# Pacing the indirect DMAs that build and read the node map on the GpSimd queue

A Trainium2 kernel in raw Bass, reviewed for correctness before it was run.

## The reference

~~~python
import numpy as np
import jax
import jax.numpy as jnp
def _softmax(x, axis=-1):
    return jax.nn.softmax(x, axis=axis)
def _gelu(x):
    return jax.nn.gelu(x, approximate=True)
def _silu(x):
    return jax.nn.silu(x)
def _sigmoid(x):
    return jax.nn.sigmoid(x)
def _layernorm(x, axis=-1, eps=1e-05):
    m = jnp.mean(x, axis=axis, keepdims=True)
    v = jnp.var(x, axis=axis, keepdims=True)
    return (x - m) / jnp.sqrt(v + eps)
def _scatter_add(tgt, idx, src, axis=0):
    return tgt.at[idx].add(src)
def _segment_sum(src, seg, n):
    return jax.ops.segment_sum(src, seg, n)
kernel_name = 'mk_gnn_resnorm_d4_gnn_r32_adcf17'
def setup_inputs(seed: int=0):
    np.random.seed(seed)
    _w = jnp.asarray
    def _rec_inputs():
        import jax
        import jax.numpy as jnp
        _gk = jax.random.key(seed)
        x = -0.000202 + 1 * jax.random.normal(jax.random.fold_in(_gk, 1), (50000, 128), jnp.float32)
        src = jax.random.randint(jax.random.fold_in(_gk, 2), (25000,), 0, 50000, jnp.int32)
        dst = jnp.minimum((50000 * jax.random.uniform(jax.random.fold_in(_gk, 3), (25000,)) ** 2.0).astype(jnp.int32), 49999)
        _o = jnp.argsort(dst, stable=True)
        src = src[_o]
        dst = dst[_o]
        edge_attr_32 = 0.000196303 + 1.00016 * jax.random.normal(jax.random.fold_in(_gk, 11), (25000, 32), jnp.float32)
        edge_attr_64 = 0.000133148 + 1.00009 * jax.random.normal(jax.random.fold_in(_gk, 12), (25000, 64), jnp.float32)
        edge_weight = jax.random.uniform(jax.random.fold_in(_gk, 14), (25000,), jnp.float32, 0.0, 0.999999)
        return (x, src, dst, edge_attr_32, edge_attr_64, edge_weight)
    x, src, dst, edge_attr_32, edge_attr_64, edge_weight = _rec_inputs()
    def _L0_gnn_setup():
        import jax, jax.numpy as jnp
        import numpy as np
        N = 50000
        E = 18750
        D = 128
        H = 4
        C = D // H
        NEG_SLOPE = 0.2
        LN_EPS = 1e-05
        key = jax.random.key(seed)
        ks = jax.random.split(key, 6)
        s = 1.0 / np.sqrt(D)
        x = jax.random.normal(ks[0], (N, D), jnp.float32)
        edge_index = jax.random.randint(ks[1], (2, E), 0, N, dtype=jnp.int64)
        W = jax.random.normal(ks[2], (D, H * C), jnp.float32) * s
        att_src = jax.random.normal(ks[3], (H, C), jnp.float32) * s
        att_dst = jax.random.normal(ks[4], (H, C), jnp.float32) * s
        bias = jnp.zeros((H * C,), jnp.float32)
        gamma = jnp.ones((D,), jnp.float32)
        beta = jnp.zeros((D,), jnp.float32)
        return {'x': x, 'edge_index': edge_index, 'W': W, 'att_src': att_src, 'att_dst': att_dst, 'bias': bias, 'gamma': gamma, 'beta': beta}
    _L0_gnn_all = _L0_gnn_setup()
    _L0_gnn_in = {k: v for k, v in _L0_gnn_all.items() if k in ('W', 'att_src', 'att_dst', 'bias', 'gamma', 'beta')}
    del _L0_gnn_all
    def _L1_gnn_setup():
        import jax, jax.numpy as jnp
        import numpy as np
        N_NODES = 625
        N_EDGES = 20000
        NODE_DIM = 128
        HIDDEN = 128
        NUM_LAYERS = 3
        key = jax.random.key(seed)
        ks = jax.random.split(key, 6)
        x = jax.random.normal(ks[0], (N_NODES, NODE_DIM), dtype=jnp.float32)
        edge_index = jax.random.randint(ks[1], (2, N_EDGES), 0, N_NODES, dtype=jnp.int64)
        s = 1.0 / np.sqrt(NODE_DIM)
        W_in = jax.random.uniform(ks[2], (NODE_DIM, HIDDEN), jnp.float32, -s, s)
        b_in = jax.random.uniform(ks[3], (HIDDEN,), jnp.float32, -s, s)
        sh = 1.0 / np.sqrt(HIDDEN)
        Ws = jax.random.uniform(ks[4], (NUM_LAYERS, HIDDEN, HIDDEN), jnp.float32, -sh, sh)
        bs = jax.random.uniform(ks[5], (NUM_LAYERS, HIDDEN), jnp.float32, -sh, sh)
        return {'x': x, 'edge_index': edge_index, 'W_in': W_in, 'b_in': b_in, 'Ws': Ws, 'bs': bs}
    _L1_gnn_all = _L1_gnn_setup()
    _L1_gnn_in = {k: v for k, v in _L1_gnn_all.items() if k in ('W_in', 'b_in', 'Ws', 'bs')}
    del _L1_gnn_all
    def _L2_gnn_setup():
        import jax, jax.numpy as jnp
        import numpy as np
        import math
        N_NODES = 50000
        N_EDGES = 25000
        D = 128
        H = 8
        HD = D // H
        ED = 32
        key = jax.random.key(seed)
        ks = jax.random.split(key, 16)
        s = 1.0 / math.sqrt(D)
        se = 1.0 / math.sqrt(ED)
        return {'x': jax.random.normal(ks[0], (N_NODES, D), jnp.float32), 'edge_index': jax.random.randint(ks[1], (2, N_EDGES), 0, N_NODES, jnp.int64), 'edge_attr': jax.random.normal(ks[2], (N_EDGES, ED), jnp.float32), 'Wq': jax.random.normal(ks[3], (D, D), jnp.float32) * s, 'bq': jnp.zeros((D,), jnp.float32), 'Wk': jax.random.normal(ks[4], (D, D), jnp.float32) * s, 'bk': jnp.zeros((D,), jnp.float32), 'Wv': jax.random.normal(ks[5], (D, D), jnp.float32) * s, 'bv': jnp.zeros((D,), jnp.float32), 'We': jax.random.normal(ks[6], (ED, H), jnp.float32) * se, 'be': jnp.zeros((H,), jnp.float32), 'Wo': jax.random.normal(ks[7], (D, D), jnp.float32) * s, 'bo': jnp.zeros((D,), jnp.float32), 'gamma': jnp.ones((D,), jnp.float32), 'beta': jnp.zeros((D,), jnp.float32)}
    _L2_gnn_all = _L2_gnn_setup()
    _L2_gnn_in = {k: v for k, v in _L2_gnn_all.items() if k in ('Wq', 'bq', 'Wk', 'bk', 'Wv', 'bv', 'We', 'be', 'Wo', 'bo', 'gamma', 'beta')}
    del _L2_gnn_all
    def _L3_gnn_setup():
        import jax, jax.numpy as jnp
        import numpy as np
        N = 3125
        E = 50000
        IN = 128
        H = 4
        C = 32
        ED = 64
        def _forward(x, edge_weight, edge_attr, Wq, Wk, Wv, We, gate, bias, src, dst):
            n = x.shape[0]
            q_s = (x @ Wq).reshape(n, H, C).sum(-1)
            k_s = (x @ Wk).reshape(n, H, C).sum(-1)
            v = (x @ Wv).reshape(n, H, C)
            e_s = edge_attr @ We.reshape(ED, H, C).sum(-1)
            inv_sqrt_c = 1.0 / jnp.sqrt(jnp.asarray(C, x.dtype))
            alpha = (q_s[dst] + k_s[src] + e_s) * inv_sqrt_c
            alpha = alpha + gate[None, :] * edge_weight[:, None]
            alpha = jnp.where(alpha >= 0, alpha, 0.2 * alpha)
            amax = jax.ops.segment_max(alpha, dst, num_segments=n)
            amax = jnp.where(jnp.isfinite(amax), amax, 0.0)
            ex = jnp.exp(alpha - amax[dst])
            denom = jax.ops.segment_sum(ex, dst, num_segments=n)
            attn = ex / (denom[dst] + 1e-16)
            msg = v[src] * attn[:, :, None]
            out = jax.ops.segment_sum(msg, dst, num_segments=n)
            return out.reshape(n, H * C) + bias
        key = jax.random.key(seed)
        ks = jax.random.split(key, 9)
        x = jax.random.normal(ks[0], (N, IN), jnp.float32)
        edge_index = jax.random.randint(ks[1], (2, E), 0, N, dtype=jnp.int32)
        edge_weight = jax.random.uniform(ks[2], (E,), jnp.float32)
        edge_attr = jax.random.normal(ks[3], (E, ED), jnp.float32)
        sq = float(np.sqrt(2.0 / (IN + H * C)))
        se = float(np.sqrt(2.0 / (ED + H * C)))
        Wq = jax.random.normal(ks[4], (IN, H * C), jnp.float32) * sq
        Wk = jax.random.normal(ks[5], (IN, H * C), jnp.float32) * sq
        Wv = jax.random.normal(ks[6], (IN, H * C), jnp.float32) * sq
        We = jax.random.normal(ks[7], (ED, H * C), jnp.float32) * se
        gate = jnp.ones((H,), jnp.float32)
        bias = jnp.zeros((H * C,), jnp.float32)
        return {'x': x, 'edge_index': edge_index, 'edge_weight': edge_weight, 'edge_attr': edge_attr, 'Wq': Wq, 'Wk': Wk, 'Wv': Wv, 'We': We, 'gate': gate, 'bias': bias}
    _L3_gnn_all = _L3_gnn_setup()
    _L3_gnn_in = {k: v for k, v in _L3_gnn_all.items() if k in ('Wq', 'Wk', 'Wv', 'We', 'gate', 'bias')}
    del _L3_gnn_all
    return {'x': x, 'src': src, 'dst': dst, 'edge_attr_32': edge_attr_32, 'edge_attr_64': edge_attr_64, 'edge_weight': edge_weight, 'L0_gnn_W': _L0_gnn_in['W'], 'L0_gnn_att_src': _L0_gnn_in['att_src'], 'L0_gnn_att_dst': _L0_gnn_in['att_dst'], 'L0_gnn_bias': _L0_gnn_in['bias'], 'L0_gnn_gamma': _L0_gnn_in['gamma'], 'L0_gnn_beta': _L0_gnn_in['beta'], 'L1_gnn_W_in': _L1_gnn_in['W_in'], 'L1_gnn_b_in': _L1_gnn_in['b_in'], 'L1_gnn_Ws': _L1_gnn_in['Ws'], 'L1_gnn_bs': _L1_gnn_in['bs'], 'L2_gnn_Wq': _L2_gnn_in['Wq'], 'L2_gnn_bq': _L2_gnn_in['bq'], 'L2_gnn_Wk': _L2_gnn_in['Wk'], 'L2_gnn_bk': _L2_gnn_in['bk'], 'L2_gnn_Wv': _L2_gnn_in['Wv'], 'L2_gnn_bv': _L2_gnn_in['bv'], 'L2_gnn_We': _L2_gnn_in['We'], 'L2_gnn_be': _L2_gnn_in['be'], 'L2_gnn_Wo': _L2_gnn_in['Wo'], 'L2_gnn_bo': _L2_gnn_in['bo'], 'L2_gnn_gamma': _L2_gnn_in['gamma'], 'L2_gnn_beta': _L2_gnn_in['beta'], 'L3_gnn_Wq': _L3_gnn_in['Wq'], 'L3_gnn_Wk': _L3_gnn_in['Wk'], 'L3_gnn_Wv': _L3_gnn_in['Wv'], 'L3_gnn_We': _L3_gnn_in['We'], 'L3_gnn_gate': _L3_gnn_in['gate'], 'L3_gnn_bias': _L3_gnn_in['bias']}
def reference(x, src, dst, edge_attr_32, edge_attr_64, edge_weight, L0_gnn_W, L0_gnn_att_src, L0_gnn_att_dst, L0_gnn_bias, L0_gnn_gamma, L0_gnn_beta, L1_gnn_W_in, L1_gnn_b_in, L1_gnn_Ws, L1_gnn_bs, L2_gnn_Wq, L2_gnn_bq, L2_gnn_Wk, L2_gnn_bk, L2_gnn_Wv, L2_gnn_bv, L2_gnn_We, L2_gnn_be, L2_gnn_Wo, L2_gnn_bo, L2_gnn_gamma, L2_gnn_beta, L3_gnn_Wq, L3_gnn_Wk, L3_gnn_Wv, L3_gnn_We, L3_gnn_gate, L3_gnn_bias):
    import jax
    import jax.numpy as jnp
    def _L0_gnn_ref(x, edge_index, W, att_src, att_dst, bias, gamma, beta):
        import jax, jax.numpy as jnp
        import numpy as np
        N = 50000
        E = 18750
        D = 128
        H = 4
        C = D // H
        NEG_SLOPE = 0.2
        LN_EPS = 1e-05
        n = x.shape[0]
        h = (x @ W).reshape(n, H, C)
        loops = jnp.arange(n, dtype=edge_index.dtype)
        src = jnp.concatenate([edge_index[0], loops])
        dst = jnp.concatenate([edge_index[1], loops])
        a_src = jnp.einsum('nhc,hc->nh', h, att_src)
        a_dst = jnp.einsum('nhc,hc->nh', h, att_dst)
        e = jax.nn.leaky_relu(a_src[src] + a_dst[dst], NEG_SLOPE)
        m = jax.ops.segment_max(e, dst, num_segments=n)
        e = jnp.exp(e - m[dst])
        denom = jax.ops.segment_sum(e, dst, num_segments=n)
        alpha = e / (denom[dst] + 1e-16)
        msg = h[src] * alpha[:, :, None]
        out = jax.ops.segment_sum(msg, dst, num_segments=n).reshape(n, H * C) + bias
        f = jax.nn.gelu(out, approximate=False)
        mu = jnp.mean(f, axis=-1, keepdims=True)
        var = jnp.var(f, axis=-1, keepdims=True)
        f = (f - mu) / jnp.sqrt(var + LN_EPS) * gamma + beta
        return f + x
    def _L1_gnn_ref(x, edge_index, W_in, b_in, Ws, bs):
        import jax, jax.numpy as jnp
        import numpy as np
        N_NODES = 625
        N_EDGES = 20000
        NODE_DIM = 128
        HIDDEN = 128
        NUM_LAYERS = 3
        N = x.shape[0]
        loop = jnp.arange(N, dtype=edge_index.dtype)
        src = jnp.concatenate([edge_index[0], loop])
        dst = jnp.concatenate([edge_index[1], loop])
        deg = jax.ops.segment_sum(jnp.ones_like(dst, dtype=x.dtype), dst, num_segments=N)
        dis = jax.lax.rsqrt(jnp.where(deg > 0, deg, 1.0))
        norm = dis[src] * dis[dst]
        h = x @ W_in + b_in
        for i in range(Ws.shape[0]):
            xw = h @ Ws[i]
            msg = xw[src] * norm[:, None]
            agg = jax.ops.segment_sum(msg, dst, num_segments=N) + bs[i]
            h = jax.nn.relu(agg)
        return h
    def _L2_gnn_ref(x, edge_index, edge_attr, Wq, bq, Wk, bk, Wv, bv, We, be, Wo, bo, gamma, beta):
        import jax, jax.numpy as jnp
        import numpy as np
        import math
        N_NODES = 50000
        N_EDGES = 25000
        D = 128
        H = 8
        HD = D // H
        ED = 32
        n = x.shape[0]
        residual = x
        q = (x @ Wq + bq).reshape(n, H, HD)
        k = (x @ Wk + bk).reshape(n, H, HD)
        v = (x @ Wv + bv).reshape(n, H, HD)
        src = edge_index[0]
        dst = edge_index[1]
        score = jnp.einsum('ehd,ehd->eh', q[dst], k[src]) / math.sqrt(HD)
        score = score + edge_attr @ We + be
        m = jax.ops.segment_max(score, dst, num_segments=n)
        exp_s = jnp.exp(score - m[dst])
        ssum = jax.ops.segment_sum(exp_s, dst, num_segments=n)
        attn = exp_s / (ssum[dst] + 1e-08)
        msg = attn[..., None] * v[src]
        out = jax.ops.segment_sum(msg, dst, num_segments=n)
        out = out.reshape(n, D) @ Wo + bo
        h = out + residual
        mu = h.mean(-1, keepdims=True)
        var = ((h - mu) ** 2).mean(-1, keepdims=True)
        return (h - mu) / jnp.sqrt(var + 1e-05) * gamma + beta
    def _L3_gnn_ref(x, edge_index, edge_weight, edge_attr, Wq, Wk, Wv, We, gate, bias):
        import jax, jax.numpy as jnp
        import numpy as np
        N = 3125
        E = 50000
        IN = 128
        H = 4
        C = 32
        ED = 64
        def _forward(x, edge_weight, edge_attr, Wq, Wk, Wv, We, gate, bias, src, dst):
            n = x.shape[0]
            q_s = (x @ Wq).reshape(n, H, C).sum(-1)
            k_s = (x @ Wk).reshape(n, H, C).sum(-1)
            v = (x @ Wv).reshape(n, H, C)
            e_s = edge_attr @ We.reshape(ED, H, C).sum(-1)
            inv_sqrt_c = 1.0 / jnp.sqrt(jnp.asarray(C, x.dtype))
            alpha = (q_s[dst] + k_s[src] + e_s) * inv_sqrt_c
            alpha = alpha + gate[None, :] * edge_weight[:, None]
            alpha = jnp.where(alpha >= 0, alpha, 0.2 * alpha)
            amax = jax.ops.segment_max(alpha, dst, num_segments=n)
            amax = jnp.where(jnp.isfinite(amax), amax, 0.0)
            ex = jnp.exp(alpha - amax[dst])
            denom = jax.ops.segment_sum(ex, dst, num_segments=n)
            attn = ex / (denom[dst] + 1e-16)
            msg = v[src] * attn[:, :, None]
            out = jax.ops.segment_sum(msg, dst, num_segments=n)
            return out.reshape(n, H * C) + bias
        src, dst = (edge_index[0], edge_index[1])
        return _forward(x, edge_weight, edge_attr, Wq, Wk, Wv, We, gate, bias, src, dst)
    edge_index = jnp.stack([src, dst])
    x = _layernorm(x + _L0_gnn_ref(x, edge_index, L0_gnn_W, L0_gnn_att_src, L0_gnn_att_dst, L0_gnn_bias, L0_gnn_gamma, L0_gnn_beta), axis=-1)
    x = _layernorm(x + _L1_gnn_ref(x, edge_index, L1_gnn_W_in, L1_gnn_b_in, L1_gnn_Ws, L1_gnn_bs), axis=-1)
    x = _layernorm(x + _L2_gnn_ref(x, edge_index, edge_attr_32, L2_gnn_Wq, L2_gnn_bq, L2_gnn_Wk, L2_gnn_bk, L2_gnn_Wv, L2_gnn_bv, L2_gnn_We, L2_gnn_be, L2_gnn_Wo, L2_gnn_bo, L2_gnn_gamma, L2_gnn_beta), axis=-1)
    x = _layernorm(x + _L3_gnn_ref(x, edge_index, edge_weight, edge_attr_64, L3_gnn_Wq, L3_gnn_Wk, L3_gnn_Wv, L3_gnn_We, L3_gnn_gate, L3_gnn_bias), axis=-1)
    return x
_drawn_inputs = setup_inputs
def setup_inputs(seed=0):
    import zlib
    import numpy as np
    out = dict(_drawn_inputs(seed))
    spreads = {'L0_gnn_bias': (0.0, 0.1),
     'L0_gnn_gamma': (1.0, 0.2),
     'L0_gnn_beta': (0.0, 0.1),
     'L2_gnn_bq': (0.0, 2.0),
     'L2_gnn_bk': (0.0, 2.0),
     'L2_gnn_bv': (0.0, 0.365),
     'L2_gnn_be': (0.0, 2.0),
     'L2_gnn_bo': (0.0, 0.1),
     'L2_gnn_gamma': (1.0, 0.2),
     'L2_gnn_beta': (0.0, 0.1),
     'L3_gnn_gate': (1.0, 0.6),
     'L3_gnn_bias': (0.0, 0.1)}
    factors = {'L0_gnn_att_dst': 2.708, 'L1_gnn_b_in': 8.0, 'L3_gnn_Wq': 2.899}
    for name, (base, spread) in spreads.items():
        noise = np.random.default_rng([zlib.crc32(name.encode()), seed]).standard_normal(out[name].shape)
        drawn = base * np.exp(spread * noise) if base else spread * noise
        out[name] = jnp.asarray(drawn.astype(out[name].dtype))
    for name, factor in factors.items():
        out[name] = (out[name] * factor).astype(out[name].dtype)
    return out
~~~

## The kernel before

This version passed the check below.

Parts that the change does not touch are left out, as marked.

~~~python
from contextlib import ExitStack
import concourse.bass as bass
from concourse import mybir
F32 = mybir.dt.float32
I32 = mybir.dt.int32
U32 = mybir.dt.uint32
ALU = mybir.AluOpType
ACT = mybir.ActivationFunctionType
AX = mybir.AxisListType
P = 128
D = 128
SUB = 4
CH = P * SUB
NODES, EDGES = 50000, 25000
EL = 5
N_CH = -(-NODES // (2 * CH))
E_IT = -(-EDGES // (CH * EL))
NT = N_CH * 2 * CH
ET = E_IT * EL * CH
TILES = ET // P
COLS = TILES + EL * SUB
HOP0_LAG, HOP4_LAG, HOP5_LAG = 171, 138, 137
FAR = 1000000
BIG = 3.0e38
EPS = 1e-5
ROOT = float(D) ** 0.5
MAGIC = 0x5f3759df
def build(nc, x, src, dst, ea32, ea64, ew, w, out):
    ctx = ExitStack()
    def sb(name, shape, dt=F32):
        return ctx.enter_context(nc.sbuf_tensor(name, shape, dt))
    def dram(name, shape, dt=F32):
        return nc.dram_tensor(name, shape, dt, kind="Internal").ap()
    sems, handles = {}, []
    def S(name):
        if name not in sems:
            if len(sems) == len(handles):
                handles.append(ctx.enter_context(nc.semaphore(f"signal_{len(handles)}")))
            sems[name] = handles[len(sems)]
        return sems[name]
    pool_dma = {n: ctx.enter_context(nc.semaphore(n)) for n in
                ["edges", "map_written", "map_read"] + [f"gathered{L}" for L in range(EL)] + [f"gcn{k}" for k in range(6)] + [f"scattered{L}" for L in range(EL)]}
    def new_phase():
        sems.clear()
    def all_meet():
        numbers = sorted(s.num for s in handles)
        assert numbers == list(range(numbers[0], numbers[0] + len(numbers)))
        nc.all_engine_barrier()
        nc.gpsimd.sem_clear(range(numbers[0], numbers[0] + len(numbers)))
        nc.all_engine_barrier()
    tables = [dram(f"table_{n}", [NT + ET, D]) for n in ("xw0", "xw1", "xw2", "x2", "x3")]
    x1_slots = dram("x1_slots", [ET, D])
    node_map = dram("node_map", [NT, 1], U32)
    pen_row = dram("pen_row", [1, ET])
    nst_row = dram("nst_row", [1, ET])
    cnt_row = dram("cnt_row", [1, ET])
    dis_row = dram("dis_row", [1, ET])
    ident = sb("ident", [P, P])
    ones = sb("ones", [1, P])
    eps = sb("eps", [P, 1])
    W0 = sb("W0", [P, D])
    WI0 = sb("WI0", [P, D])
    WS = [None, sb("WS1", [P, D]), sb("WS2", [P, D])]
    src_rep, dst_rep, self_rep = (sb(n, [P, D]) for n in ("src_rep", "dst_rep", "self_rep"))
    xw0_bias_row = sb("xw0_bias_row", [1, D])
    xw0_bias = sb("xw0_bias", [P, D])
    bias0_col = sb("bias0_col", [P, 1])
    h1_bias = sb("h1_bias", [P, 1])
    h2_bias = sb("h2_bias", [P, 1])
    bias0, gamma0, beta0 = (sb(n, [P, D]) for n in ("bias0", "gamma0", "beta0"))
    bs_row = [None, None, sb("bs_row2", [P, D])]
    bs_col = [sb(f"bs_col{i}", [P, 1]) for i in range(3)]
    Wq, Wk, Wv, Wo = (sb(n, [P, D]) for n in ("Wq", "Wk", "Wv", "Wo"))
    bq, bk, bv = (sb(n, [P, 1]) for n in ("bq", "bk", "bv"))
    bo, gamma2, beta2 = (sb(n, [P, D]) for n in ("bo", "gamma2", "beta2"))
    we2_rep = sb("we2_rep", [33, D])
    head_sum = sb("head_sum", [P, D])
    q3_rep, k3_rep, Wv3 = (sb(n, [P, D]) for n in ("q3_rep", "k3_rep", "Wv3"))
    we3_rep = sb("we3_rep", [65, D])
    bias3 = sb("bias3", [P, D])
    sel4, sel8 = sb("sel4", [P, 4]), sb("sel8", [P, 8])
    src_idx = sb("src_idx", [P, COLS], U32)
    dst_idx = sb("dst_idx", [P, COLS], U32)
    end_idx = sb("end_idx", [P, COLS], U32)
    slot_idx = sb("slot_idx", [P, COLS], U32)
    own_idx = sb("own_idx", [P, COLS], U32)
    slot_no = sb("slot_no", [P, COLS], U32)
    dis = sb("dis", [P, COLS])
    ps = ctx.enter_context(nc.psum_tensor("ps", [P, 8, CH], F32))
    def rows4(t):
        return t.rearrange("p (j f) -> p j f", j=SUB)
    def each_row(row):
        return row[:, None, :].to_broadcast([P, SUB, D])
    def by_row(cols, width=D):
        return cols[:, :, None].to_broadcast([P, cols.shape[1], width])
    with ExitStack() as tmp:
        def tb(name, shape, dt=F32):
            return tmp.enter_context(nc.sbuf_tensor(name, shape, dt))
        H = TILES // 2
        edge_i = tb("edge_i", [H, 2, 4, P], I32)
        edge_f = tb("edge_f", [H, 2, 4, P])
        mark = tb("mark", [H, 2, 5, P])
        att = tb("att", [P, 2, D])
        prod = tb("prod", [P, 4, D])
        sums = tb("sums", [P, 6, 4])
        Win, WinT, Ws0 = tb("Win", [P, D]), tb("WinT", [P, D]), tb("Ws0", [P, D])
        b_in_rep = tb("b_in_rep", [P, P])
        b_in, bs0c = tb("b_in", [P, 1]), tb("bs0c", [P, 1])
        We2, We3 = tb("We2", [33, 8]), tb("We3", [64, D])
        We3s = tb("We3s", [65, 4])
        Wq3, Wk3 = tb("Wq3", [P, D]), tb("Wk3", [P, D])
        node_no = tb("node_no", [P, NT // P], U32)
        cnt_in = tb("cnt_in", [1, ET // 8])
        cnt_out = tb("cnt_out", [1, ET // 8])
        one_row = tb("one_row", [1, ET // 8])
        cnt_last = tb("cnt_last", [1, 1])
        deg_rows = tb("deg_rows", [H, 2, P])
        deg = tb("deg", [P, TILES])
        root_rows = tb("root_rows", [H, 2, P])
        dis_rows = tb("dis_rows", [H, 2, P])
        cols = [(b_in, w["L1_gnn_b_in"]), (bias0_col, w["L0_gnn_bias"]),
                *[(bs_col[k], w["L1_gnn_bs"][k]) for k in range(3)], (bs0c, w["L1_gnn_bs"][0]), (h2_bias, w["L1_gnn_bs"][1]),
                (bq, w["L2_gnn_bq"]), (bk, w["L2_gnn_bk"]), (bv, w["L2_gnn_bv"])]
        rows = [(bias0, w["L0_gnn_bias"]), (gamma0, w["L0_gnn_gamma"]), (beta0, w["L0_gnn_beta"]),
                (bs_row[2], w["L1_gnn_bs"][2]), (bo, w["L2_gnn_bo"]),
                (gamma2, w["L2_gnn_gamma"]), (beta2, w["L2_gnn_beta"]), (bias3, w["L3_gnn_bias"]),
                (att[:, 0, :], w["L0_gnn_att_src"].rearrange("h c -> (h c)")),
                (att[:, 1, :], w["L0_gnn_att_dst"].rearrange("h c -> (h c)"))]
        mats = [(W0, w["L0_gnn_W"]), (Win, w["L1_gnn_W_in"]), (Ws0, w["L1_gnn_Ws"][0]),
                (WS[1], w["L1_gnn_Ws"][1]), (WS[2], w["L1_gnn_Ws"][2]),
                (Wq, w["L2_gnn_Wq"]), (Wk, w["L2_gnn_Wk"]), (Wv, w["L2_gnn_Wv"]), (Wo, w["L2_gnn_Wo"]),
                (Wv3, w["L3_gnn_Wv"]), (Wq3, w["L3_gnn_Wq"]), (Wk3, w["L3_gnn_Wk"]),
                (We3, w["L3_gnn_We"])]
        small = [(We2[0:32, :], w["L2_gnn_We"]), (We2[32:33, :], w["L2_gnn_be"][None, :]),
                 (We3s[64:65, :], w["L3_gnn_gate"][None, :])]
        loads = ([(c[:], a.rearrange("(p o) -> p o", o=1)) for c, a in cols]
                 + [(r[:, :], a[None, :].to_broadcast([P, D])) for r, a in rows]
                 + [(m[:], a) for m, a in mats] + small)
        edge_loads = [(edge_i[:, :, 0, :], src.rearrange("(h r c) -> r h c", h=2, c=P))] + [
            (edge_i[:, :, k, :], dst[o:o + ET].rearrange("(h r c) -> r h c", h=2, c=P))
            for k, o in ((1, 1), (2, 0), (3, 2))]
        with nc.Block() as block:
            @block.sync
            def _(sp):
                for to, of in loads:
                    sp.dma_start(to, of).then_inc(S("weights"), 16)
                sp.wait_ge(S("node_no"), 1)
                sp.dma_start(node_map.rearrange("(p c) o -> p (c o)", p=P), node_no[:]).then_inc(S("stored"), 16)
                sp.wait_ge(S("marks"), 2)
                for row, k in ((nst_row, 1), (pen_row, 2)):
                    sp.dma_start(row.rearrange("o (h r c) -> (o r) h c", h=2, c=P), mark[:, :, k, :]).then_inc(S("rows_stored"), 16)
                sp.wait_ge(S("rows_stored"), 32)
                for k in range(8):
                    if k:
                        sp.wait_ge(S("counted"), k)
                    piece = slice(k * (ET // 8), (k + 1) * (ET // 8))
                    sp.dma_start(cnt_in[:], nst_row[:, piece]).then_inc(S("cnt_loaded"), 16)
                    sp.wait_ge(S("counted"), k + 1)
                    sp.dma_start(cnt_row[:, piece], cnt_out[:]).then_inc(S("cnt_stored"), 16)
                    sp.wait_ge(S("cnt_stored"), 16 * (k + 1))
                sp.dma_start(deg_rows[:], cnt_row.rearrange("o (h r c) -> (o r) h c", h=2, c=P)).then_inc(S("deg_rows"), 16)
# ... lines 162 to 166 left out
            def _(pool):
                for to, of in edge_loads:
                    pool.dma_start(to, of).then_inc(pool_dma["edges"], 16)
                nc.gpsimd.iota(node_no[:], pattern=[[1, NT // P]], base=0, channel_multiplier=NT // P).then_inc(S("node_no"), 1)
                nc.gpsimd.iota(slot_no[:], pattern=[[P, COLS]], base=NT, channel_multiplier=1).then_inc(S("slot_no"), 1)
# ... lines 172 to 216 left out
            def _(v):
                V = nc.vector
                v.wait_ge(pool_dma["edges"], 64)
                V.tensor_copy(edge_f[:], edge_i[:]).then_inc(S("edges_f"), 1)
                v.wait_ge(S("edges_f"), 1)
# ... lines 222 to 307 left out
            return L - back - since + 1
        def due(self, eng, name, L, back=0, each=1):
            n = self.count(name, L, back)
            if n is not None:
                eng.wait_ge(S(name), n * each)
        def due_dma(self, eng, name, L, back=0):
            if self.count(name, L, back) is not None:
                eng.wait_ge(S(f"{name}{(L - back) % self.n}"), 16)
        def issue(self, name, L):
            self.issued.append(S(f"{name}{L}"))
            return self.issued[-1]
        def end_dmas(self, eng):
            for sem in self.issued:
                eng.wait_ge(sem, 16)
    def turns(n_it, turn_of):
        turn_of(0, True, False)
        with nc.Fori(1, n_it) as it:
            turn_of(it, True, True)
        turn_of(n_it, False, True)
    def ln_plan(n, stats, root, scale, apply):
        return {n + ".stats": (stats, f"{n}_st {n}_mv"), n + ".root": (root, n + "_sd"),
                n + ".scale": (scale, f"{n}_rs {n}_nm"), n + ".apply": (apply, n + "_out")}
    def ln_stats(v, c, n, L, b, t, ready):
        c.due(v, ready, L)
        for j in range(SUB):
            nc.vector.bn_stats(b["st"][:, 6 * j:6 * j + 6], t[:, j * D:(j + 1) * D]).then_inc(S(n + "_st"), 1)
        c.due(v, n + "_st", L, each=SUB)
        for j in range(SUB):
            nc.vector.bn_aggr(b["mv"][:, 2 * j:2 * j + 2], b["st"][:, 6 * j:6 * j + 6]).then_inc(S(n + "_mv"), 1)
    def ln_root(act, c, n, L, b):
        c.due(act, n + "_mv", L, each=SUB)
        var = b["mv"].rearrange("p (j t) -> p j t", t=2)[:, :, 1]
        nc.scalar.activation(b["sd"][:], var, ACT.Sqrt, bias=eps[:, 0:1]).then_inc(S(n + "_sd"), 1)
    def ln_scale(v, c, n, L, b):
        c.due(v, n + "_sd", L)
        nc.vector.reciprocal(b["rs"][:], b["sd"][:]).then_inc(S(n + "_rs"), 1)
        c.due(v, n + "_rs", L)
        mean = b["mv"].rearrange("p (j t) -> p j t", t=2)[:, :, 0]
        nc.vector.scalar_tensor_tensor(out=b["nm"][:], in0=mean, scalar=-1.0, in1=b["rs"][:],
                                       op0=ALU.mult, op1=ALU.mult).then_inc(S(n + "_nm"), 1)
    def ln_apply(act, c, n, L, b, to, t):
        c.due(act, n + "_nm", L)
        for j in range(SUB):
            last = nc.scalar.activation(to[:, j * D:(j + 1) * D], t[:, j * D:(j + 1) * D], ACT.Identity,
                                        scale=b["rs"][:, j:j + 1], bias=b["nm"][:, j:j + 1])
        last.then_inc(S(n + "_out"), 1)
    def ln_act(act, step, B, n, to, of):
        @step(n + ".root")
        def _(L, i):
            ln_root(act, step, n, L, B[L])
        @step(n + ".apply")
        def _(L, i):
            ln_apply(act, step, n, L, B[L], B[L][to], B[L][of])
    def ln_vector(v, step, B, n, of, ready):
        @step(n + ".stats")
        def _(L, i):
            ln_stats(v, step, n, L, B[L], B[L][of], ready)
        @step(n + ".scale")
        def _(L, i):
            ln_scale(v, step, n, L, B[L])
    def turn(pe, to, t, width=P):
        for j in range(SUB):
            last = nc.tensor.transpose(to[0:width, j * P:(j + 1) * P], t[:, j * width:(j + 1) * width], ident[:])
        return last
    def rows_times(pe, to, tT, W, bias_row=None):
        for j in range(SUB):
            last = nc.tensor.matmul(to[:, j * D:(j + 1) * D], tT[:, j * P:(j + 1) * P], W[:],
                                    start=True, stop=bias_row is None)
            if bias_row is not None:
                last = nc.tensor.matmul(to[:, j * D:(j + 1) * D], ones[:], bias_row[:], start=False, stop=True)
        return last
    def lane_buffers(stack, tag, names):
        b = {n: stack.enter_context(nc.sbuf_tensor(f"{n}_{tag}", [P, CH], F32)) for n in names.split()}
        for n, width in (("st", 6 * SUB), ("mv", 2 * SUB), ("sd", SUB), ("rs", SUB), ("nm", SUB)):
            b[n] = stack.enter_context(nc.sbuf_tensor(f"{n}_{tag}", [P, width], F32))
        return b
    def wide(table, c):
        return table[c * 2 * CH:(c + 1) * 2 * CH, :].rearrange("(p j) f -> p (j f)", j=2 * SUB)
    def wide_rows(t):
        return t.rearrange("p (j f) -> p j f", f=D)
    def row_of_all(row, n=2 * SUB):
        return row[:, None, :].to_broadcast([P, n, D])
    new_phase()
    with ExitStack() as tmp:
        def ring(name, n, shape=(P, 2 * CH)):
            return [tmp.enter_context(nc.sbuf_tensor(f"{name}_{k}", list(shape), F32)) for k in range(n)]
        x_in, t_b, x1_b, x2_b, hf_b = ring("x_in", 3), ring("t_b", 2), ring("x1_b", 3), ring("x2_b", 3), ring("hf_b", 3)
        xw_b = [ring(f"xw{k}_b", 2) for k in range(3)]
        v_b, hd_b, s_b, x3_b = ring("v_b", 2), ring("hd_b", 2), ring("s_b", 2), ring("x3_b", 2)
        a_b, d_b, h3_b = ring("a_b", 1)[0], ring("d_b", 1)[0], ring("h3_b", 1)[0]
        xT, gT, x1T, h1T, h2T = (ring(n, 2, (P, CH)) for n in ("xT", "gT", "x1T", "h1T", "h2T"))
        raw = ring("raw", 2, (P, 6, 8, 6))
        rs, nm = ring("rs", 2, (P, 6, 8)), ring("nm", 2, (P, 6, 8))
        mean = ring("mean", 1, (P, 6, 8))[0]
        sm = ring("sm", 1, (P, 48, 2))[0]
        dm, big, half_y, hx, wx = (ring(n, 1, (P, 48))[0] for n in ("dm", "big", "half_y", "hx", "wx"))
        shifted = tmp.enter_context(nc.sbuf_tensor("shifted", [P, 48], I32))
        LNA, LNB, LNC, LND, LNE, LNF = range(6)
        T_XT, T_H, T_G, T_A, T_B, T_C, T_D = ps[:, 0, :], ps[:, 1, :], (ps[:, 2, :], ps[:, 3, :]), ps[:, 4, :], ps[:, 5, :], ps[:, 6, :], ps[:, 7, :]
        def live(c):
            return 0 <= c < N_CH
        def half(t, h):
            return t[:, h * CH:(h + 1) * CH]
        def landed(eng, name, slots, c):
            eng.wait_ge(S(f"{name}{c % slots}"), 16 * (c // slots + 1))
        with nc.Block() as block:
            @block.sync
            def _(sp):
                def store(table, rows, name, slots, c, ready, count):
                    sp.wait_ge(S(ready), count)
                    sp.dma_start(wide(table, c), rows[c % slots][:]).then_inc(S(f"{name}{c % slots}"), 16)
                for t in range(-1, N_CH + 8):
                    c = t + 1
                    if live(c):
                        if c >= 3:
                            sp.wait_ge(S("xT_ps"), 2 * (c - 2))
                            sp.wait_ge(S("w"), c - 2)
                        sp.dma_start(x_in[c % 3][:], wide(x, c)).then_inc(S(f"x_in{c % 3}"), 16)
                    if live(t - 5):
                        store(tables[3], x2_b, "x2_out", 3, t - 5, "x2", 2 * (t - 4))
                    if live(t - 7):
                        store(tables[4], x3_b, "x3_out", 2, t - 7, "x3", 2 * (t - 6))
                    if live(t - 3):
                        store(tables[0], xw_b[0], "xw0_out", 2, t - 3, "xw0", 2 * (t - 2))
                        store(tables[1], xw_b[1], "xw1_out", 2, t - 3, "xw1", 2 * (t - 2))
                    if live(t - 8):
                        store(out, hf_b, "out", 3, t - 8, "f_out", 2 * (t - 7))
                    if live(t - 3):
                        store(tables[2], xw_b[2], "xw2_out", 2, t - 3, "xw2", 2 * (t - 2))
                for name, slots in (("x2_out", 3), ("x3_out", 2), ("xw0_out", 2), ("xw1_out", 2), ("xw2_out", 2), ("out", 3)):
                    for c in range(N_CH - slots, N_CH):
                        landed(sp, name, slots, c)
            @block.gpsimd
            def _(pool):
                for t in range(TILES):
                    pool.indirect_dma_start(out=node_map, out_offset=bass.IndirectOffsetOnAxis(ap=end_idx[:, t:t + 1], axis=0),
                                            in_=slot_no[:, t:t + 1], in_offset=None,
                                            bounds_check=NT - 1, oob_is_err=False).then_inc(pool_dma["map_written"], 16)
                pool.wait_ge(pool_dma["map_written"], 16 * TILES)
                for t in range(TILES):
                    for of, to in ((src_idx, slot_idx), (dst_idx, own_idx)):
                        pool.indirect_dma_start(out=to[:, t:t + 1], out_offset=None, in_=node_map,
                                                in_offset=bass.IndirectOffsetOnAxis(ap=of[:, t:t + 1], axis=0),
                                                bounds_check=NT - 1, oob_is_err=False).then_inc(pool_dma["map_read"], 16)
                pool.wait_ge(pool_dma["map_read"], 32 * TILES)
            @block.tensor
            def _(pe):
                def turn_x(c, h):
                    if h == 0:
                        landed(pe, "x_in", 3, c)
                    pe.wait_ge(S("xT"), 2 * c + h)
                    turn(pe, T_XT, half(x_in[c % 3], h)).then_inc(S("xT_ps"), 1)
                def times_W0(c, h):
                    pe.wait_ge(S("xT"), 2 * c + h + 1)
                    pe.wait_ge(S("gelu"), 2 * c + h)
                    nc.tensor.matmul(T_H, W0[:], xT[h][:], start=True, stop=True).then_inc(S("h_ps"), 1)
                def turn_g(c, h):
                    pe.wait_ge(S("gelu"), 2 * c + h + 1)
                    if c:
                        pe.wait_ge(S("ag"), 8 * (c - 1) + 4 * h + 4)
                    turn(pe, T_G[h], gT[h]).then_inc(S("g_ps"), 1)
                for t in range(N_CH + 3):
                    f, m = live(t), live(t - 3)
                    c = t - 3
                    if f:
                        turn_x(t, 0)
                    if m:
                        pe.wait_ge(S("b_out"), 2 * c + 1)
                        if c:
                            pe.wait_ge(S("xw2"), 2 * c)
                        turn(pe, T_A, half(x1_b[c % 3], 0)).then_inc(S("x1T_ps"), 1)
                        pe.wait_ge(S("b_out"), 2 * c + 2)
                        if c:
                            pe.wait_ge(S("xw1"), 2 * c)
                        turn(pe, T_B, half(x1_b[c % 3], 1)).then_inc(S("x1T_ps"), 1)
                        pe.wait_ge(S("x1T"), 2 * c + 1)
                        nc.tensor.matmul(T_C, WI0[:], x1T[0][:], start=True, stop=True).then_inc(S("h1_ps"), 1)
                        rows_times(pe, T_D, x1T[0], WI0).then_inc(S("xw0_ps"), 1)
                    if f:
                        times_W0(t, 0)
                    if m:
                        pe.wait_ge(S("x1T"), 2 * c + 2)
                        nc.tensor.matmul(T_A, WI0[:], x1T[1][:], start=True, stop=True).then_inc(S("h1_ps"), 1)
                        rows_times(pe, T_B, x1T[1], WI0).then_inc(S("xw0_ps"), 1)
                    if f:
                        turn_x(t, 1)
                    if m:
                        pe.wait_ge(S("h1T"), 2 * c + 1)
                        nc.tensor.matmul(T_C, WS[1][:], h1T[0][:], start=True, stop=True).then_inc(S("h2_ps"), 1)
                        pe.wait_ge(S("xw0"), 2 * c + 1)
                        rows_times(pe, T_D, h1T[0], WS[1]).then_inc(S("xw1_ps"), 1)
                    if f:
                        turn_g(t, 0)
                        times_W0(t, 1)
                    if m:
                        pe.wait_ge(S("h1T"), 2 * c + 2)
                        nc.tensor.matmul(T_A, WS[1][:], h1T[1][:], start=True, stop=True).then_inc(S("h2_ps"), 1)
                        pe.wait_ge(S("xw0"), 2 * c + 2)
                        rows_times(pe, T_B, h1T[1], WS[1]).then_inc(S("xw1_ps"), 1)
                        pe.wait_ge(S("h2T"), 2 * c + 1)
                        rows_times(pe, T_C, h2T[0], WS[2]).then_inc(S("xw2_ps"), 1)
                    if f:
                        turn_g(t, 1)
                    if m:
                        pe.wait_ge(S("h2T"), 2 * c + 2)
                        rows_times(pe, T_A, h2T[1], WS[2]).then_inc(S("xw2_ps"), 1)
            @block.scalar
            def _(act):
                def apply(n, to, of, r, b, h, ready):
                    for j in range(4):
                        k = 4 * h + j
                        last = nc.scalar.activation(to[:, k * D:(k + 1) * D], of(k), ACT.Identity,
                                                    scale=r[:, n, k:k + 1], bias=b[:, n, k:k + 1])
                    last.then_inc(S(ready), 1)
                def copy_xT(c, h):
                    act.wait_ge(S("xT_ps"), 2 * c + h + 1)
                    nc.scalar.copy(xT[h][:], T_XT).then_inc(S("xT"), 1)
                def gelu(c, h):
                    act.wait_ge(S("h_ps"), 2 * c + h + 1)
                    nc.scalar.activation(gT[h][:], T_H, ACT.Gelu, bias=bias0_col[:, 0:1]).then_inc(S("gelu"), 1)
                for t in range(N_CH + 9):
                    f, m = live(t), live(t - 3)
                    c = t - 3
                    r, b = rs[t % 2], nm[t % 2]
                    if f:
                        copy_xT(t, 0)
                    if m:
                        act.wait_ge(S("x1T_ps"), 2 * c + 1)
                        nc.scalar.copy(x1T[0][:], T_A).then_inc(S("x1T"), 1)
                        act.wait_ge(S("x1T_ps"), 2 * c + 2)
                        nc.scalar.copy(x1T[1][:], T_B).then_inc(S("x1T"), 1)
                    act.wait_ge(S("scaled"), t + 1)
                    if m:
                        act.wait_ge(S("h1_ps"), 2 * c + 1)
                        nc.scalar.activation(h1T[0][:], T_C, ACT.Relu, bias=h1_bias[:, 0:1]).then_inc(S("h1T"), 1)
                    if f:
                        gelu(t, 0)
                    if m:
                        act.wait_ge(S("h1_ps"), 2 * c + 2)
                        nc.scalar.activation(h1T[1][:], T_A, ACT.Relu, bias=h1_bias[:, 0:1]).then_inc(S("h1T"), 1)
                    if f:
                        copy_xT(t, 1)
                    if live(t - 5):
                        q = t - 5
                        if q >= 3:
                            landed(act, "x2_out", 3, q - 3)
                            act.wait_ge(S("w2"), q - 2)
                        for h in range(2):
                            apply(LNC, x2_b[q % 3], lambda k: v_b[q % 2][:, k * D:(k + 1) * D], r, b, h, "x2")
                    if m:
                        act.wait_ge(S("h2_ps"), 2 * c + 1)
                        nc.scalar.activation(h2T[0][:], T_C, ACT.Relu, bias=h2_bias[:, 0:1]).then_inc(S("h2T"), 1)
                        act.wait_ge(S("xw1_ps"), 2 * c + 1)
                        if c >= 2:
                            landed(act, "xw1_out", 2, c - 2)
                        nc.scalar.copy(half(xw_b[1][c % 2], 0), T_D).then_inc(S("xw1"), 1)
                    if live(t - 7):
                        q = t - 7
                        if q >= 2:
                            landed(act, "x3_out", 2, q - 2)
                        for h in range(2):
                            apply(LNE, x3_b[q % 2], lambda k: s_b[q % 2][:, k * D:(k + 1) * D], r, b, h, "x3")
                    if f:
                        gelu(t, 1)
                    if m:
                        act.wait_ge(S("h2_ps"), 2 * c + 2)
                        nc.scalar.activation(h2T[1][:], T_A, ACT.Relu, bias=h2_bias[:, 0:1]).then_inc(S("h2T"), 1)
                    if m:
                        act.wait_ge(S("xw1_ps"), 2 * c + 2)
                        nc.scalar.copy(half(xw_b[1][c % 2], 1), T_B).then_inc(S("xw1"), 1)
                    if live(t - 2):
                        q = t - 2
                        if q >= 3:
                            act.wait_ge(S("v"), q - 2)
                        for h in range(2):
                            apply(LNB, x1_b[q % 3], lambda k: t_b[q % 2][:, k * D:(k + 1) * D], r, b, h, "b_out")
# ... lines 584 to 597 left out
            def _(v):
                V = nc.vector
# ... lines 600 to 740 left out
    class Hop:
        def __init__(self, stack, tag, plan, n, lag, names, gathers, maximum=True):
            self.plan, self.n, self.lag, self.n_it = plan, n, lag, ET // (CH * n)
            self.B = [lane_buffers(stack, f"{tag}_{L}", names) for L in range(n)]
            for L, b in enumerate(self.B):
                if maximum:
                    b["M"] = stack.enter_context(nc.sbuf_tensor(f"M_{tag}_{L}", [P, CH + 1], F32))
                    b["dn"] = stack.enter_context(nc.sbuf_tensor(f"dn_{tag}_{L}", [P, 32], F32))
                    b["rd"] = stack.enter_context(nc.sbuf_tensor(f"rd_{tag}_{L}", [P, 32], F32))
                b["dis"] = stack.enter_context(nc.sbuf_tensor(f"dis_{tag}_{L}", [P, SUB], F32))
                for g in gathers:
                    b[g] = stack.enter_context(nc.sbuf_tensor(f"{g}_{tag}_{L}", [P, CH], F32))
                    b["idx_" + g] = stack.enter_context(nc.sbuf_tensor(f"idx_{tag}_{g}_{L}", [P, SUB], U32))
# ... lines 754 to 762 left out
        def gather(self, pool, step, i, L, copied):
# ... lines 764 to 767 left out
            for g, (table, rows, idx) in self.gathers.items():
                for t in range(SUB):
                    pool.indirect_dma_start(out=b[g][:, t * D:(t + 1) * D], out_offset=None, in_=table,
                                            in_offset=bass.IndirectOffsetOnAxis(ap=b["idx_" + g][:, t:t + 1], axis=0),
                                            bounds_check=rows - 1, oob_is_err=False).then_inc(pool_dma[f"gathered{L}"], 16)
        def gather_steps(self, pool, step, read):
            if step.first:
# ... lines 775 to 782 left out
        def due_gathered(self, eng, i, L):
            eng.wait_ge(pool_dma[f"gathered{L}"], (i + 1) * self.per + arrived[L])
        def end_gathers(self, pool):
            for L in range(self.n):
                arrived[L] += (self.n_it + 1) * self.per
                pool.wait_ge(pool_dma[f"gathered{L}"], arrived[L])
        def before(self, L):
            return self.B[(L - 1) % self.n]
# ... lines 791 to 794 left out
    def run_maximum(v, step, hop, L, score, limit, ready):
        V = nc.vector
# ... lines 797 to 813 left out
    def run_sums(v, step, hop, L, value, bias, ready):
        V = nc.vector
# ... lines 816 to 830 left out
    def divide(v, step, b, L, num_rows, den_r, heads, eps_den, to):
        V = nc.vector
# ... lines 833 to 841 left out
    K = [ps[:, k, :] for k in range(8)]
# ... lines 843 to 852 left out
    with ExitStack() as tmp:
        hop = Hop(tmp, "h0", plan, EL, HOP0_LAG, "xsT xdT pen z zs p F den num msg u v w x1 xw",
                  {"gs": (x, NT, src_idx), "gd": (x, NT, dst_idx)})
        B = hop.B
        def hop0_turn(it, new, old):
            with nc.Block() as block:
# ... lines 859 to 971 left out
                def _(v):
                    V = nc.vector
# ... lines 974 to 1031 left out
    E_CH = ET // CH
    for layer in range(3):
        last_layer = layer == 2
        new_phase()
        with ExitStack() as tmp:
            def ring(name, n, width=CH):
                return [tmp.enter_context(nc.sbuf_tensor(f"{name}_g{layer}_{k}", [P, width], F32)) for k in range(n)]
# ... lines 1039 to 1042 left out
            T_X, T_O, T_W = (ps[:, 0, :], ps[:, 1, :]), (ps[:, 2, :], ps[:, 3, :]), (ps[:, 4, :], ps[:, 5, :])
# ... lines 1044 to 1053 left out
            with nc.Block() as block:
# ... lines 1055 to 1077 left out
                def _(pool):
                    for c in range(E_CH):
                        if c >= 6:
                            pool.wait_ge(S("xsT_ps"), c - 5)
                        for j in range(SUB):
                            k = c * SUB + j
                            pool.indirect_dma_start(out=gs[c % 6][:, j * D:(j + 1) * D], out_offset=None, in_=tables[layer],
                                                    in_offset=bass.IndirectOffsetOnAxis(ap=slot_idx[:, k:k + 1], axis=0),
                                                    bounds_check=NT + ET - 1, oob_is_err=False).then_inc(pool_dma[f"gcn{c % 6}"], 16)
                    for c in range(E_CH - 6, E_CH):
                        pool.wait_ge(pool_dma[f"gcn{c % 6}"], gather_count(c))
                @block.tensor
                def _(pe):
                    for t in range(E_CH + 3):
                        if live(t):
                            if t >= 2:
                                pe.wait_ge(S("agg"), t - 1)
                            pe.wait_ge(pool_dma[f"gcn{t % 6}"], gather_count(t))
                            turn(pe, T_X[t % 2], gs[t % 6]).then_inc(S("xsT_ps"), 1)
                            landed(pe, "own_in", 4, t)
# ... lines 1098 to 1145 left out
                def _(v):
                    V = nc.vector
# ... lines 1148 to 1193 left out
    for kind in (2, 3):
# ... lines 1195 to 1216 left out
        with ExitStack() as tmp:
            hop = Hop(tmp, f"t{kind}", plan, EL, lag, "xsT xdT pen kb qk p F den num msg xo " + ("w" if kind == 2 else "u x4"),
                      {"gs": (table, NT + ET, slot_idx), "own": (table, NT + ET, own_idx)})
            B = hop.B
            for L, b in enumerate(B):
                b["ea"] = tmp.enter_context(nc.sbuf_tensor(f"ea_{kind}_{L}", [P, SUB * width], F32))
                b["eaT"] = tmp.enter_context(nc.sbuf_tensor(f"eaT_{kind}_{L}", [width + 1, CH], F32))
                if kind == 2:
                    b["o"], b["u"], b["v"], b["xn"] = b["kb"], b["F"], b["p"], b["msg"]
                else:
                    b["o"] = b["kb"]
                    b["end_now"] = tmp.enter_context(nc.sbuf_tensor(f"end_now_{L}", [P, SUB], U32))
            flag = tmp.enter_context(nc.sbuf_tensor(f"flag{kind}", [1, EL], F32))
            def attention_turn(it, new, old):
                with nc.Block() as block:
# ... lines 1232 to 1253 left out
                    def _(pool):
# ... lines 1255 to 1264 left out
                        if kind == 3:
                            @step("scatter")
                            def _(L, i):
# ... lines 1268 to 1271 left out
                                for t in range(SUB):
                                    pool.indirect_dma_start(out=out, out_offset=bass.IndirectOffsetOnAxis(ap=b["end_now"][:, t:t + 1], axis=0),
                                                            in_=b["x4"][:, t * D:(t + 1) * D], in_offset=None,
                                                            bounds_check=NODES - 1, oob_is_err=False).then_inc(pool_dma[f"scattered{L}"], 16)
                            @step("scattered")
                            def _(L, i):
                                pool.wait_ge(pool_dma[f"scattered{L}"], (i + 1) * (16 * SUB))
                                nc.gpsimd.tensor_tensor(flag[:, L:L + 1], eps[0:1, :], eps[0:1, :], ALU.add).then_inc(S("x4_free"), 1)
                        step.run()
# ... lines 1281 to 1385 left out
                    def _(v):
                        V = nc.vector
# ... lines 1388 to 1449 left out
def kernel(**inputs):
# ... lines 1451 to 1467 left out
    def declare(name, a):
        return nc.dram_tensor(name, list(a.shape), mybir.dt.from_np(a.dtype), kind="ExternalInput").ap()
    edge = [declare(n, a) for n, a in arrays.items()]
    w = {n: declare(n, a) for n, a in weights.items()}
    out = nc.dram_tensor("out", [NT, D], F32, kind="ExternalOutput").ap()
# ... lines 1473 to 1476 left out
~~~

## The change

The change bounds how many node-map DMAs the GpSimd queue keeps outstanding. A constant, `MAP_AHEAD = 4`, sets the depth. Before each further scatter into `node_map`, and before each further pair of gathers from it, the queue waits until the DMA issued about four places earlier has completed. The full waits after each loop stay, so later phases still see a complete map and complete index tiles.

~~~diff
--- before.py
+++ after.py
@@ -22,8 +22,9 @@
 HOP0_LAG, HOP4_LAG, HOP5_LAG = 171, 138, 137
 FAR = 1000000
 BIG = 3.0e38
 EPS = 1e-5
+MAP_AHEAD = 4
 ROOT = float(D) ** 0.5
 MAGIC = 0x5f3759df
 def build(nc, x, src, dst, ea32, ea64, ew, w, out):
     ctx = ExitStack()
@@ -439,13 +440,17 @@
                         landed(sp, name, slots, c)
             @block.gpsimd
             def _(pool):
                 for t in range(TILES):
+                    if t >= MAP_AHEAD:
+                        pool.wait_ge(pool_dma["map_written"], 16 * (t - MAP_AHEAD + 1))
                     pool.indirect_dma_start(out=node_map, out_offset=bass.IndirectOffsetOnAxis(ap=end_idx[:, t:t + 1], axis=0),
                                             in_=slot_no[:, t:t + 1], in_offset=None,
                                             bounds_check=NT - 1, oob_is_err=False).then_inc(pool_dma["map_written"], 16)
                 pool.wait_ge(pool_dma["map_written"], 16 * TILES)
                 for t in range(TILES):
+                    if 2 * t >= MAP_AHEAD:
+                        pool.wait_ge(pool_dma["map_read"], 16 * (2 * t - MAP_AHEAD + 1))
                     for of, to in ((src_idx, slot_idx), (dst_idx, own_idx)):
                         pool.indirect_dma_start(out=to[:, t:t + 1], out_offset=None, in_=node_map,
                                                 in_offset=bass.IndirectOffsetOnAxis(ap=of[:, t:t + 1], axis=0),
                                                 bounds_check=NT - 1, oob_is_err=False).then_inc(pool_dma["map_read"], 16)
~~~

## The check

The check is the build for the chip, then a run in the instruction-level simulator with its race detector on. The run must end, and the outputs must be finite and agree with the reference within bounds. The ways it can end:

A. it passes
B. a data race: two accesses to the same memory (SBUF, PSUM or DRAM) that nothing orders, a PSUM bank conflict among them
C. a semaphore race: a wait that different increments can meet, or an increment or clear that is not ordered with a wait and can change what the wait sees
D. deadlock or hang: instructions wait on each other for ever, whether the build finds the cycle, the simulator stops, or the run times out
E. NaN or inf turns up in an output or on the way
F. wrong values: finite, but they differ from the reference by more than the check allows
G. a read of memory that was never written or still holds another tile's data, or an access out of bounds
H. the build refuses the kernel: no space, an operand or instruction that the hardware rules do not allow, or a check of the builder such as low-precision accumulation
I. the chip stops the program with an error

## The review, before the run

**Sizes.** `E_IT` = ceil(25000/2560) = 10, `ET` = 25600 and `TILES` = 200. The write loop issues 200 scatters, so `map_written` ends at 3200. The read loop issues 400 gathers, so `map_read` ends at 6400. The final waits `16 * TILES` and `32 * TILES` match these totals and are unchanged.

**Deadlock.** At write trip t, t DMAs are issued and the wait asks for 16*(t-3), which is at most what they supply. At t = 4 it asks for 16 of a possible 64. At read trip t, 2t gathers are issued and the wait asks for 16*(2t-3). At t = 2 it asks for 16 of 64. Every wait can be met by DMAs already issued on the same queue, and no other engine is involved.

**Depth.** Three older scatters plus the new one gives four in flight. On the read side it is three older gathers plus two new ones, so five. That is harmless.

**Data ordering.** The gathers read `node_map` only after `pool.wait_ge(pool_dma["map_written"], 16 * TILES)`, which is every increment of that semaphore. Each gather writes its own column of `slot_idx` or `own_idx`. The scatter source `slot_no` and the three index tensors come from the previous phase. No buffer is reused under the new waits, so no new memory race or uninitialised read appears.

**Values, shapes, build.** Operands, bounds and dtypes of the DMAs are unchanged. A wait on the GpSimd queue is an ordinary instruction, and the added instruction count is small.

**Semaphore meaning, the doubtful place.** The line is `pool.wait_ge(pool_dma["map_written"], 16 * (t - MAP_AHEAD + 1))`. At t = 4, scatters 0, 1, 2 and 3 are all in flight, and all increment the one semaphore `map_written`. The wait for 16 is meant to say that scatter 0 has landed. Nothing makes scatter 0's sixteen increments arrive first: ten from scatter 0 and six from scatter 1 also reach 16, as would sixteen from scatter 2.

The Trainium skill's page "DMA: Bandwidth & Descriptors" describes this arithmetic. A DMA posts its sixteen increments from engines that finish independently, so two DMAs in flight on one semaphore can fill each other's count. Its rule is one semaphore per in-flight slot. Sharing the GpSimd queue does not order the completions.

The same holds at every later write trip. It also holds in the read loop from t = 2, where `16 * (2 * t - MAP_AHEAD + 1)` asks for 16 while four gathers are outstanding.

The rest of the kernel avoids this form. `gcn{c % 6}` gives each of six ring slots its own semaphore, although all those gathers leave the same GpSimd queue. `gathered{L}` is per lane and is waited on at the full count of the lane's gathers. `x_in{c % 3}` and the stores are per slot. `cnt_stored` takes increasing counts, but SP waits for each store before issuing the next. The old map loops waited only for the grand total, which only the full set of increments can meet.

The new waits are therefore the only intermediate counts, in the code shown, over a semaphore with several DMAs outstanding. No data depends on them, so the numbers would stay right. A detector that checks semaphores as well as memory has grounds to report a wait that different increments can meet. The least trusted place is the write-loop wait at t = 4, which executes first.

What could save it is a detector that treats completions on one queue as ordered, or that reports only conflicting memory accesses. No line of the kernel relies on either.

Chances: A 0.25, B 0.03, C 0.66, D 0.02, E 0.005, F 0.01, G 0.005, H 0.015, I 0.005.

Forecast: C

## The result

The version failed with a semaphore race.

~~~text
SemaphoreRace: Pool (I-1095) waits for semaphore $101 map_written >= 16, which can be met by Pool (I-1083) (incremented it to 16) and also by Pool (I-1092) (incremented it to 64): on hardware the wait may pass after either.
~~~

## The repair

A later version passed the same check. Against the failing version:

~~~diff
--- before.py
+++ after.py
@@ -17,36 +17,35 @@
 E_IT = -(-EDGES // (CH * EL))
 NT = N_CH * 2 * CH
 ET = E_IT * EL * CH
 TILES = ET // P
 COLS = TILES + EL * SUB
 HOP0_LAG, HOP4_LAG, HOP5_LAG = 171, 138, 137
 FAR = 1000000
 BIG = 3.0e38
 EPS = 1e-5
-MAP_AHEAD = 4
 ROOT = float(D) ** 0.5
 MAGIC = 0x5f3759df
 def build(nc, x, src, dst, ea32, ea64, ew, w, out):
     ctx = ExitStack()
     def sb(name, shape, dt=F32):
         return ctx.enter_context(nc.sbuf_tensor(name, shape, dt))
     def dram(name, shape, dt=F32):
         return nc.dram_tensor(name, shape, dt, kind="Internal").ap()
     sems, handles = {}, []
     def S(name):
         if name not in sems:
             if len(sems) == len(handles):
                 handles.append(ctx.enter_context(nc.semaphore(f"signal_{len(handles)}")))
             sems[name] = handles[len(sems)]
         return sems[name]
     pool_dma = {n: ctx.enter_context(nc.semaphore(n)) for n in
-                ["edges", "map_written", "map_read"] + [f"gathered{L}" for L in range(EL)] + [f"gcn{k}" for k in range(6)] + [f"scattered{L}" for L in range(EL)]}
+                ["edges"] + [f"map_written{k}" for k in range(4)] + [f"map_read{k}" for k in range(2)] + [f"gathered{L}" for L in range(EL)] + [f"gcn{k}" for k in range(6)] + [f"scattered{L}" for L in range(EL)]}
     def new_phase():
         sems.clear()
     def all_meet():
         numbers = sorted(s.num for s in handles)
         assert numbers == list(range(numbers[0], numbers[0] + len(numbers)))
         nc.all_engine_barrier()
         nc.gpsimd.sem_clear(range(numbers[0], numbers[0] + len(numbers)))
         nc.all_engine_barrier()
     tables = [dram(f"table_{n}", [NT + ET, D]) for n in ("xw0", "xw1", "xw2", "x2", "x3")]
@@ -435,32 +434,34 @@
                         store(out, hf_b, "out", 3, t - 8, "f_out", 2 * (t - 7))
                     if live(t - 3):
                         store(tables[2], xw_b[2], "xw2_out", 2, t - 3, "xw2", 2 * (t - 2))
                 for name, slots in (("x2_out", 3), ("x3_out", 2), ("xw0_out", 2), ("xw1_out", 2), ("xw2_out", 2), ("out", 3)):
                     for c in range(N_CH - slots, N_CH):
                         landed(sp, name, slots, c)
             @block.gpsimd
             def _(pool):
                 for t in range(TILES):
-                    if t >= MAP_AHEAD:
-                        pool.wait_ge(pool_dma["map_written"], 16 * (t - MAP_AHEAD + 1))
+                    if t >= 4:
+                        pool.wait_ge(pool_dma[f"map_written{t % 4}"], 16 * (t // 4))
                     pool.indirect_dma_start(out=node_map, out_offset=bass.IndirectOffsetOnAxis(ap=end_idx[:, t:t + 1], axis=0),
                                             in_=slot_no[:, t:t + 1], in_offset=None,
-                                            bounds_check=NT - 1, oob_is_err=False).then_inc(pool_dma["map_written"], 16)
-                pool.wait_ge(pool_dma["map_written"], 16 * TILES)
+                                            bounds_check=NT - 1, oob_is_err=False).then_inc(pool_dma[f"map_written{t % 4}"], 16)
+                for k in range(4):
+                    pool.wait_ge(pool_dma[f"map_written{k}"], 16 * len(range(k, TILES, 4)))
                 for t in range(TILES):
-                    if 2 * t >= MAP_AHEAD:
-                        pool.wait_ge(pool_dma["map_read"], 16 * (2 * t - MAP_AHEAD + 1))
+                    if t >= 2:
+                        pool.wait_ge(pool_dma[f"map_read{t % 2}"], 32 * (t // 2))
                     for of, to in ((src_idx, slot_idx), (dst_idx, own_idx)):
                         pool.indirect_dma_start(out=to[:, t:t + 1], out_offset=None, in_=node_map,
                                                 in_offset=bass.IndirectOffsetOnAxis(ap=of[:, t:t + 1], axis=0),
-                                                bounds_check=NT - 1, oob_is_err=False).then_inc(pool_dma["map_read"], 16)
-                pool.wait_ge(pool_dma["map_read"], 32 * TILES)
+                                                bounds_check=NT - 1, oob_is_err=False).then_inc(pool_dma[f"map_read{t % 2}"], 16)
+                for k in range(2):
+                    pool.wait_ge(pool_dma[f"map_read{k}"], 32 * len(range(k, TILES, 2)))
             @block.tensor
             def _(pe):
                 def turn_x(c, h):
                     if h == 0:
                         landed(pe, "x_in", 3, c)
                     pe.wait_ge(S("xT"), 2 * c + h)
                     turn(pe, T_XT, half(x_in[c % 3], h)).then_inc(S("xT_ps"), 1)
                 def times_W0(c, h):
                     pe.wait_ge(S("xT"), 2 * c + h + 1)
~~~

## Which parts matter

Each of these was run through the same check:

- the repair without its part at lines 26 to 26 (from `MAP_AHEAD = 4`) of the failing version: passed the check

## Why

The fault is one running count over a semaphore with several DMAs outstanding. The write loop attaches `.then_inc(pool_dma["map_written"], 16)` to every scatter. From `t >= MAP_AHEAD` it then waits with `pool.wait_ge(pool_dma["map_written"], 16 * (t - MAP_AHEAD + 1))`.

With `MAP_AHEAD = 4` the threshold is 16 only at t = 4, so that trip is the wait in the message. Four scatters have been issued by then, t = 0 to 3, worth 64 increments, and no earlier wait separates them. The message matches: one scatter took the semaphore to 16 and another took it to 64, the first and fourth increments of 16. The instruction numbers fit t = 0 for I-1083 and t = 3 for I-1092.

The wait is satisfied by any 16 of those 64. Its formula reads as "scatter 0 has landed", but the sixteen can be a mixture from several of the four scatters. Queue order does not settle it, because nothing in the code orders the completions of DMAs issued back to back on GpSimd.

The read loop has the same form. At t = 2 it waits for 16 on `map_read` with four gathers issued. The message names only the write-loop wait. Whether the read loop alone would be reported is not run.

In the repair, the lines that remove the fault are the per-slot semaphores and the waits rewritten for them.

- Writes: scatter t increments `map_written{t % 4}`, and trip t first waits for `16 * (t // 4)` on that semaphore. At t = 4 only scatter 0 has been issued on slot 0 and the wait is for 16. At t = 8 scatters 0 and 4 have been issued and the wait is for 32. Each wait asks for every increment issued so far on its semaphore, so only one set of DMAs can meet it.
- Reads: both gathers of a trip share `map_read{t % 2}`, and the wait is for `32 * (t // 2)`. The pair still shares a semaphore while in flight. That is sound because the wait asks for both in full. At t = 2 it needs all 32 increments of the t = 0 pair.
- Final waits: `TILES` is 200. Each of four write semaphores ends at 16 * 50 = 800, 3200 in all. Each of two read semaphores ends at 32 * 100 = 3200, 6400 in all. These equal the old totals, so the gathers still start after all scatters.

This cures the fault and does not merely silence the check. The pacing is kept, and each wait now names definite DMAs: at most four scatters, or four gathers, are in flight. The change to the `pool_dma` name list is needed because the new names are looked up there.

Removing `MAP_AHEAD = 4` has nothing to do with it. The repair that keeps that line passed.

The evidence does not settle two things. The write and read halves were not run apart. Why the tool named the fourth scatter as the alternative is not shown. Removing the new waits altogether restores the earlier loops, which passed, but gives up the pacing.

## On a chip

The ambiguity is real on a chip: the Trainium skill's page "DMA: Bandwidth & Descriptors" says two in-flight DMAs on one semaphore can fill each other's count, and reports stale data read behind such a wait. By the code, no data hangs on these waits, since the gathers and later phases stand behind the full totals, so the values should stay right and only the bound on DMAs in flight becomes loose. Whether that looser bound does harm is not shown.

## The review in hindsight

The review was right, in letter, cause and place. The deciding step was to list what is outstanding at t = 4, "scatters 0, 1, 2 and 3 are all in flight, and all increment the one semaphore", and to see that other sums also reach 16. The comparison with `gcn{c % 6}` supported it: those gathers leave the same queue yet have a semaphore per slot, which is also the shape of the repair.

It also separated the meaning of the semaphore from the safety of the data, so the correct final totals did not pull it towards a pass.

There is one real flaw. The "Depth" paragraph says "three older scatters plus the new one gives four in flight", which takes the wait to mean that a particular scatter has finished. By the review's own later argument the wait bounds only outstanding increments: up to 48 may be missing before the next issue, and they can be spread over more than three scatters. The pacing was therefore not the depth it stated.

## What to carry to other kernels

When a change adds throttling to a stream of DMAs, list at each new wait every DMA issued on that semaphore and not yet known complete. If several are outstanding and the threshold is below the full count issued on that semaphore so far, different DMAs can meet it, and a shared issuing queue does not help. Give each in-flight slot its own semaphore and wait for everything issued on it so far; where several DMAs share a slot, check that the wait asks for all of them and that nothing more is issued on that semaphore before the wait has passed, unless the issuing engine is already ordered after all of them, as SP is by waiting for each `cnt_stored` store before issuing the next. A correct total at the end does not excuse an ambiguous count on the way.
